# Initial credit on five completion semaphores of the fused attention and FFN block, with the waits on them rebased, and one added wait in the row-maximum loop

A Trainium2 kernel in raw Bass, reviewed for correctness before it was run.

## The reference

~~~python
import numpy as np
import jax
import jax.numpy as jnp
def _softmax(x, axis=-1):
    return jax.nn.softmax(x, axis=axis)
def _gelu(x):
    return jax.nn.gelu(x, approximate=True)
def _silu(x):
    return jax.nn.silu(x)
def _sigmoid(x):
    return jax.nn.sigmoid(x)
def _layernorm(x, axis=-1, eps=1e-05):
    m = jnp.mean(x, axis=axis, keepdims=True)
    v = jnp.var(x, axis=axis, keepdims=True)
    return (x - m) / jnp.sqrt(v + eps)
def _scatter_add(tgt, idx, src, axis=0):
    return tgt.at[idx].add(src)
def _segment_sum(src, seg, n):
    return jax.ops.segment_sum(src, seg, n)
kernel_name = 'mk_seq_preln_d1_jaxref_r4_848234'
def setup_inputs(seed: int=0):
    np.random.seed(seed)
    _w = jnp.asarray
    def _L0_attn_setup():
        import jax, jax.numpy as jnp
        import numpy as np
        N_EMBD = 256
        N_HEAD = 16
        HEAD_DIM = N_EMBD // N_HEAD
        LATENT_DIM = N_EMBD // 2
        B, T = (4, 512)
        key = jax.random.key(seed)
        ks = jax.random.split(key, 5)
        def init(k, fan_in, fan_out):
            bound = 1.0 / np.sqrt(fan_in)
            return jax.random.uniform(k, (fan_in, fan_out), jnp.float32, -bound, bound)
        return {'x': jax.random.normal(ks[0], (B, T, N_EMBD), jnp.float32), 'Wc_down': init(ks[1], N_EMBD, LATENT_DIM), 'Wq_up': init(ks[2], LATENT_DIM, N_EMBD), 'Wkv_up': init(ks[3], LATENT_DIM, 2 * HEAD_DIM), 'Wc_proj': init(ks[4], N_EMBD, N_EMBD)}
    _L0_attn_in = _L0_attn_setup()
    def _L0_ffn_setup():
        import jax, jax.numpy as jnp
        import numpy as np
        B, S, N_EMBD = (4, 1024, 256)
        HIDDEN = 4 * N_EMBD
        M_BITS_FC = 3
        M_BITS_PROJ = 3
        BLOCK_K = 32
        def block_quant(v, m_bits, bk):
            *lead, K = v.shape
            vb = v.reshape(*lead, K // bk, bk)
            amax = jnp.max(jnp.abs(vb), axis=-1, keepdims=True)
            tiny = jnp.asarray(2.0 ** (-126), v.dtype)
            e = jnp.floor(jnp.log2(jnp.maximum(amax, tiny)))
            scale = jnp.exp2(e - m_bits)
            q = jnp.round(vb / scale) * scale
            q = vb + jax.lax.stop_gradient(q - vb)
            return q.reshape(v.shape)
        def lowprec_linear(x, w, b, m_bits, bk):
            xq = block_quant(x, m_bits, bk)
            wq = block_quant(w, m_bits, bk)
            return jnp.einsum('bsk,nk->bsn', xq, wq) + b
        key = jax.random.key(seed)
        k0, k1, k2 = jax.random.split(key, 3)
        x = jax.random.normal(k0, (B, S, N_EMBD), jnp.float32)
        w_fc = jax.random.normal(k1, (HIDDEN, N_EMBD), jnp.float32) * (1.0 / np.sqrt(N_EMBD))
        b_fc = jnp.zeros((HIDDEN,), jnp.float32)
        w_proj = jax.random.normal(k2, (N_EMBD, HIDDEN), jnp.float32) * (1.0 / np.sqrt(HIDDEN))
        b_proj = jnp.zeros((N_EMBD,), jnp.float32)
        return {'x': x, 'w_fc': w_fc, 'b_fc': b_fc, 'w_proj': w_proj, 'b_proj': b_proj}
    _L0_ffn_in = _L0_ffn_setup()
    _d = {'L0_attn_x': _L0_attn_in['x'], 'L0_attn_Wc_down': _L0_attn_in['Wc_down'], 'L0_attn_Wq_up': _L0_attn_in['Wq_up'], 'L0_attn_Wkv_up': _L0_attn_in['Wkv_up'], 'L0_attn_Wc_proj': _L0_attn_in['Wc_proj'], 'L0_ffn_w_fc': _L0_ffn_in['w_fc'], 'L0_ffn_b_fc': _L0_ffn_in['b_fc'], 'L0_ffn_w_proj': _L0_ffn_in['w_proj'], 'L0_ffn_b_proj': _L0_ffn_in['b_proj']}
    _x0 = _d['L0_attn_x']
    _d['L0_attn_x'] = jax.random.normal(jax.random.fold_in(jax.random.key(seed), 1), (8, 1024, 256), dtype=_x0.dtype)
    del _x0
    return _d
def reference(L0_attn_x, L0_attn_Wc_down, L0_attn_Wq_up, L0_attn_Wkv_up, L0_attn_Wc_proj, L0_ffn_w_fc, L0_ffn_b_fc, L0_ffn_w_proj, L0_ffn_b_proj):
    def _L0_attn_ref(x, Wc_down, Wq_up, Wkv_up, Wc_proj):
        import jax, jax.numpy as jnp
        import numpy as np
        N_EMBD = 256
        N_HEAD = 16
        HEAD_DIM = N_EMBD // N_HEAD
        LATENT_DIM = N_EMBD // 2
        B, T = (4, 512)
        Bsz, Tlen, C = x.shape
        latent = x @ Wc_down
        q = (latent @ Wq_up).reshape(Bsz, Tlen, N_HEAD, HEAD_DIM)
        kv = latent @ Wkv_up
        k, v = (kv[..., :HEAD_DIM], kv[..., HEAD_DIM:])
        scale = 1.0 / np.sqrt(HEAD_DIM)
        att = jnp.einsum('bthd,bsd->bhts', q, k) * scale
        causal = jnp.tril(jnp.ones((Tlen, Tlen), dtype=bool))
        att = jnp.where(causal[None, None], att, -jnp.inf)
        att = jax.nn.softmax(att, axis=-1)
        y = jnp.einsum('bhts,bsd->bthd', att, v).reshape(Bsz, Tlen, C)
        return y @ Wc_proj
    def _L0_ffn_ref(x, w_fc, b_fc, w_proj, b_proj):
        import jax, jax.numpy as jnp
        import numpy as np
        B, S, N_EMBD = (4, 1024, 256)
        HIDDEN = 4 * N_EMBD
        M_BITS_FC = 3
        M_BITS_PROJ = 3
        BLOCK_K = 32
        def block_quant(v, m_bits, bk):
            *lead, K = v.shape
            vb = v.reshape(*lead, K // bk, bk)
            amax = jnp.max(jnp.abs(vb), axis=-1, keepdims=True)
            tiny = jnp.asarray(2.0 ** (-126), v.dtype)
            e = jnp.floor(jnp.log2(jnp.maximum(amax, tiny)))
            scale = jnp.exp2(e - m_bits)
            q = jnp.round(vb / scale) * scale
            q = vb + jax.lax.stop_gradient(q - vb)
            return q.reshape(v.shape)
        def lowprec_linear(x, w, b, m_bits, bk):
            xq = block_quant(x, m_bits, bk)
            wq = block_quant(w, m_bits, bk)
            return jnp.einsum('bsk,nk->bsn', xq, wq) + b
        h = lowprec_linear(x, w_fc, b_fc, M_BITS_FC, BLOCK_K)
        h = jax.nn.gelu(h, approximate=False)
        return lowprec_linear(h, w_proj, b_proj, M_BITS_PROJ, BLOCK_K)
    x = L0_attn_x
    x = x + _L0_attn_ref(_layernorm(x, axis=-1), L0_attn_Wc_down, L0_attn_Wq_up, L0_attn_Wkv_up, L0_attn_Wc_proj)
    x = x + _L0_ffn_ref(_layernorm(x, axis=-1), L0_ffn_w_fc, L0_ffn_b_fc, L0_ffn_w_proj, L0_ffn_b_proj)
    return x
_drawn_inputs = setup_inputs
def setup_inputs(seed=0):
    import zlib
    import numpy as np
    out = dict(_drawn_inputs(seed))
    spreads = {'L0_ffn_b_fc': (0.0, 0.1), 'L0_ffn_b_proj': (0.0, 0.1)}
    factors = {}
    for name, (base, spread) in spreads.items():
        noise = np.random.default_rng([zlib.crc32(name.encode()), seed]).standard_normal(out[name].shape)
        drawn = base * np.exp(spread * noise) if base else spread * noise
        out[name] = jnp.asarray(drawn.astype(out[name].dtype))
    for name, factor in factors.items():
        out[name] = (out[name] * factor).astype(out[name].dtype)
    return out
~~~

## The kernel before

This version passed the check below.

Parts that the change does not touch are left out, as marked.

~~~python
from contextlib import ExitStack
import concourse.bass as bass
from concourse import mybir
F32 = mybir.dt.float32
BF16 = mybir.dt.bfloat16
I32 = mybir.dt.int32
ALU = mybir.AluOpType
ACT = mybir.ActivationFunctionType
AX = mybir.AxisListType
P = 128
B, T, C = 8, 1024, 256
H, D = 16, 16
F = 1024
NT = T // P
CHUNK = 512
NCH = T // CHUNK
KC = C // P
KF = F // P
BLK = 32
MBITS = 3
GROUP = 4
NG = H // GROUP
SCALE = 1.0 / float(D) ** 0.5
EPS = 1e-5
SAFE_SCORE = 80.0
SAFE_PRODUCT = 0.95 * SAFE_SCORE / (D * SCALE)
PAIRS = [(0, 0), (0, 1), (1, 0), (0, 2), (1, 1), (2, 0)]
NP_ = len(PAIRS)
MAXROW = NP_ * D
KROWS = MAXROW + 3
EXP_MASK = 0x7F800000
HALF_BIT = 0x00400000
ROUND = float(2 ** (23 - MBITS))
P_SLOTS = 5
LAG = 3
def attention_tiles():
    tiles, units = [], []
    for g in range(NG):
        for c in range(NCH):
            for kb in range((c + 1) * CHUNK // P):
                q0 = max(kb * P, c * CHUNK)
                w = (c + 1) * CHUNK - q0
                per = 2 if w > 256 else 4
                for h0 in range(0, GROUP, per):
                    tiles.append(dict(g=g, c=c, kb=kb, heads=list(range(h0, h0 + per)), q0=q0, w=w,
                                      step=512 if w > 256 else w, diag=kb * P >= c * CHUNK, unit=len(units)))
                units.append(dict(g=g, c=c, kb=kb, first=kb == 0, last=kb == (c + 1) * CHUNK // P - 1,
                                  tiles=[n for n, t in enumerate(tiles) if t["unit"] == len(units)]))
    return tiles, units
TILES, UNITS = attention_tiles()
NTILE, NUNIT = len(TILES), len(UNITS)
DIAGS = [n for n, t in enumerate(TILES) if t["diag"]]
NYACC = NG * NCH
PV_AT = [u["tiles"][-1] + LAG for u in UNITS]
Y_AT = [PV_AT[n] for n, u in enumerate(UNITS) if u["last"]]
PROJECT = [("T", 0, 0), ("T", 0, 1), ("LAT", 0), ("Q", 0, 0), ("Q", 0, 1), ("K", 0), ("V", 0),
           ("T", 1, 0), ("T", 1, 1), ("LAT", 1), ("Q", 1, 0), ("Q", 1, 1), ("K", 1), ("V", 1), ("FLAG",)]
PROJECT_AT = dict(zip(PROJECT, [14, 15, 17, 19, 20, 23, 24, 31, 33, 36, 39, 42, 45, 48, 58]))
FEED = [("PROJ", t) for t in range(NT // 2)] + [("XT", u) for u in range(2)]
FEED += [x for j in range(NT) for x in (("HT", j), ("F2", j))]
FEED_AT = dict(zip(FEED, [8, 9, 10, 11, 21, 22] + [x for j in range(NT) for x in (30 + 6 * j, 33 + 6 * j)]))
FFN1_AT = 25
QUANT_X_AT = [18, 19]
QUANT_H_AT = [27 + 6 * j for j in range(NT)]
# ... lines 65 to 67 left out
RECIP_AT = [Y_AT[3] + 3, Y_AT[7] + 3]
AMAX_AT = 53
N_PROJECT, N_FEED = len(PROJECT), len(FEED)
# ... lines 71 to 78 left out
def hold(eng, sem, tick, value):
    wait(eng, sem, value)
    eng.sem_inc(tick, 1)
def block_kernel(nc, x, wc_down, wq_up, wkv_up, wc_proj, w_fc, b_fc, w_proj, b_proj, out):
    ctx = ExitStack()
    with ctx:
        def sb(name, shape, dt):
            return ctx.enter_context(nc.sbuf_tensor(name, shape, dt))
        def psum(name, shape, dt=F32):
            return ctx.enter_context(nc.psum_tensor(name, shape, dt))
        def sem(name):
            return ctx.enter_context(nc.semaphore(name))
# ... lines 91 to 133 left out
        h = sb("h", [P, NT, F], F32)
        hq = sb("hq", [P, 2, F], BF16)
        hq_t = sb("hq_t", [P, 2, KF, P], BF16)
        h_exp = sb("h_exp", [P, 2, F // BLK], F32)
        s_copy = xn_t[:, :, :].rearrange("p k t -> p (k t)")
        neg_max = sb("neg_max", [P, NT, H], F32)
# ... lines 140 to 158 left out
        recip_done = sem("recip_done"); yn_done = sem("yn_done")
        x1_in = sem("x1_in"); fd_mm = sem("fd_mm"); fd_read = sem("fd_read"); ln2_stats = sem("ln2_stats")
        ln2_mv = sem("ln2_mv"); ln2_rstd = sem("ln2_rstd"); xn2_done = sem("xn2_done"); xq_done = sem("xq_done")
        ffn1_mm = sem("ffn1_mm"); gelu_done = sem("gelu_done"); hq_done = sem("hq_done"); out_done = sem("out_done")
        rm_mm = sem("rm_mm"); rm_read = sem("rm_read"); rm_max = sem("rm_max"); rm_split = sem("rm_split")
        rm_tr = sem("rm_tr"); rm_rows = sem("rm_rows"); rm_in = sem("rm_in")
        pool_tick = sem("pool_tick"); dve_tick = sem("dve_tick"); sp_tick = sem("sp_tick"); pe_tick = sem("pe_tick")
        NRM = NT * H
        RM_IN = 3 * H * 16
        Q_IN = (NP_ * GROUP + 1) * 16
        K_IN = NP_ * 16
        Y_IN = 2 * GROUP * 16
# ... lines 171 to 174 left out
        w_fc_q = probs[:, 0, :].bitcast(BF16)
        w_proj_q = probs[:, 1, :].bitcast(BF16)
        bias_row = y_t[0:1, :, :].rearrange("p k t -> p (k t)")[:, 0:F + C]
        bias_parts = den[0:1, :, :].rearrange("p k t -> p (k t)").bitcast(BF16)[:, 0:3 * (F + C)].rearrange(
            "p (s n) -> p s n", s=3)
        w_exp = [x_exp[:, :, :].rearrange("p a n -> p (a n)"), h_exp[:, :, :].rearrange("p a n -> p (a n)")]
        def bcast(exps):
            return exps.unsqueeze(2).broadcast_to([P, exps.shape[1], BLK])
        def p_view(t, slot):
            n = len(t["heads"])
            return probs[:, slot, 0:n * t["step"]].rearrange("p (n w) -> p n w", n=n)[:, :, 0:t["w"]]
        block = ctx.enter_context(nc.Block())
        def score_view(t, slot):
            n = len(t["heads"])
            return score[:, slot, 0:n * t["step"]].rearrange("p (n w) -> p n w", n=n)[:, :, 0:t["w"]]
        def run(eng, step):
            step(-1, True, False, False)
            step(0, True, True, False)
            with eng.Fori(1, B - 1) as b:
                step(b, True, True, True)
            step(B - 1, False, True, True)
            step(B, False, False, True)
        @block.sync
        def _(sp):
            sp.dma_start(xa[:, :, :], x_v[0]).then_inc(x_in, 16)
            sp.dma_start(wd[:, :, :], wc_down.rearrange("(k p) n -> p k n", p=P)).then_inc(w_in, 16)
            sp.dma_start(wq[:, :], wq_up).then_inc(w_in, 16)
            sp.dma_start(wkv[:, :], wkv_up).then_inc(w_in, 16)
            sp.dma_start(wc[:, :, :], wc_proj.rearrange("(k p) n -> p k n", p=P)).then_inc(w_in, 16)
            sp.dma_start(w_fc_raw, w_fc.rearrange("(t p) k -> p t k", p=P)).then_inc(ffw_in, 16)
            sp.dma_start(w_proj_raw, w_proj.rearrange("(t p) k -> p t k", p=P)).then_inc(ffw_in, 16)
            sp.dma_start(bias_row[0:1, 0:F], b_fc.rearrange("(a n) -> a n", a=1)).then_inc(bias_in, 16)
            sp.dma_start(bias_row[0:1, F:F + C], b_proj.rearrange("(a n) -> a n", a=1)).then_inc(bias_in, 16)
            sp.wait_ge(bias_split, 5)
            sp.wait_ge(const_ready, 1)
            for s in range(3):
                sp.dma_start(bias3[s:s + 1, :], bias_parts[0:1, s, :]).then_inc(bias3_in, 16)
            def spread_queries(c, g):
                m = g * GROUP // 8
                hold(sp, q_lo, sp_tick, c * 8 + 2 * (2 + m) + 2)
                wait(sp, s_mm, c * NTILE - NTILE + (g + 1) * NTILE // NG)
                for i, (a, _) in enumerate(PAIRS):
                    for hh in range(g * GROUP, (g + 1) * GROUP):
                        r = hh % 8 * D
                        sp.dma_start(q_rows[i * D:(i + 1) * D, hh, :], qs[r:r + D, m, a, :]).then_inc(q_in[g], 16)
                sp.dma_start(q_rows[MAXROW:KROWS, g * GROUP:(g + 1) * GROUP, :],
                             zero_rows[:, :].unsqueeze(1).broadcast_to([3, GROUP, T])).then_inc(q_in[g], 16)
            def spread_keys(c):
                wait(sp, k_lo, c * 4 + 4)
# ... lines 224 to 226 left out
            def gather_y(b, g):
                wait(sp, y_read, b * NYACC + 2 * g + 2)
                if g == 0:
                    wait(sp, fd_mm, b * N_FEED - N_FEED + NT // 2)
                for j in range(GROUP):
                    r, m = (g * GROUP + j) % 8 * D, (g * GROUP + j) // 8
                    for dst, r0 in ((y_t, 32 * j), (den, 32 * j + D)):
                        sp.dma_start(dst[r:r + D, m, :], y_raw[r0:r0 + D, g % 2, :]).then_inc(y_in[g % 2], 16)
            def step(b, project, attend, feed):
                if attend:
                    hold(sp, flag_done, sp_tick, 3 * b + 3)
                    flag = sp.value_load(safe[0:1, 0:1], min_val=0, max_val=1)
                    with sp.If(flag > 0):
                        sp.sem_inc(rm_in, RM_IN)
                if project and attend:
                    wait(sp, pj_mm, b * N_PROJECT + PROJECT.index(("T", 1, 1)) + 1)
                    sp.dma_start(xa[:, :, :], x_v[b + 1]).then_inc(x_in, 16)
                if feed:
                    gather_y(b - 1, NG - 1)
                if attend:
                    spread_queries(b, NG - 1)
                    with sp.If(flag < 1):
                        row_maxima(b)
                if feed:
                    wait(sp, out_done, 16 * b - 16)
                    sp.dma_start(x1[:, :, :], x_v[b - 1]).then_inc(x1_in, 16)
                if attend:
                    gather_y(b, 0)
                    gather_y(b, 1)
                if project:
                    spread_keys(b + 1)
                    spread_queries(b + 1, 0)
                    spread_queries(b + 1, 1)
                if attend:
                    gather_y(b, 2)
                if project:
                    spread_queries(b + 1, 2)
                if feed:
                    wait(sp, fd_read, b * N_FEED)
                    sp.dma_start(out_v[b - 1], x1[:, :, :]).then_inc(out_done, 16)
            def row_maxima(b):
                for g in range(NG):
                    wait(sp, q_in[g], (b + 1) * Q_IN)
                wait(sp, rm_rows, b + 1)
                for s in range(3):
                    for hh in range(H):
                        sp.dma_start(q_rows[MAXROW + s:MAXROW + s + 1, hh, :],
                                     nm_t[s * H + hh:s * H + hh + 1, :]).then_inc(rm_in, 16)
            run(sp, step)
            sp.wait_ge(out_done, 16 * B)
        @block.gpsimd
        def _(pool):
            gp = nc.gpsimd
            gp.memset(ident_f[:, :], 0.0).then_inc(pool_const, 1)
            gp.memset(ident_b[:, :], 0.0).then_inc(pool_const, 1)
            gp.memset(future[:, :], 0.0).then_inc(pool_const, 1)
            gp.memset(ones3[:, :], 0.0).then_inc(pool_const, 1)
            gp.memset(neg_half[:, :], -0.5)
            gp.memset(zero_rows[:, :], 0.0)
            gp.memset(amax[:, :], 0.0)
            gp.memset(v_ones[:, :, :], 1.0)
            gp.memset(bias3[:, :], 0.0).then_inc(pool_const, 1)
            pool.wait_ge(pool_const, 5)
            for m in (ident_f, ident_b):
                gp.affine_select(out=m[:, :], in_=m[:, :], compare_op=ALU.not_equal, fill=1.0, base=0,
                                 pattern=[[-1, P]], channel_multiplier=1)
            gp.affine_select(out=future[:, :], in_=future[:, :], compare_op=ALU.is_ge, fill=-3e38, base=0,
                             pattern=[[-1, P]], channel_multiplier=1)
            gp.memset(ones3[0:3, :], 1.0).then_inc(const_ready, 1)
            def mask(b, n):
                t = TILES[n]
                hold(pool, exp_done, pool_tick, b * NTILE + n + 1)
                v = p_view(t, n % P_SLOTS)[:, :, 0:P]
                gp.affine_select(out=v, in_=v, compare_op=ALU.is_ge, fill=0.0, base=0,
# ... lines 301 to 316 left out
            def project_piece(c, piece):
                done = c * N_PROJECT + PROJECT.index(piece) + 1
                if piece[0] == "Q":
                    _, u, m = piece
# ... lines 321 to 330 left out
            def step(b, project, attend, feed):
                for s in range(NTILE):
                    if project:
                        if s == NORM1_AT[0]:
                            inverse_deviation(mv, rstd, ln1_mv, ln1_rstd, b + 1)
                        if s in NORM1_AT:
                            i = NORM1_AT.index(s)
                            normalise(xa, xa, mv, rstd, ln1_rstd, xn_done, b + 1, [2 * i, 2 * i + 1])
                        for piece in at(PROJECT_AT, s):
                            project_piece(b + 1, piece)
                    if feed:
                        if s == NORM2_AT[0]:
                            inverse_deviation(mv2, rstd2, ln2_mv, ln2_rstd, b - 1)
                        if s in NORM2_AT:
                            i = NORM2_AT.index(s)
                            normalise(xn2, x1, mv2, rstd2, ln2_rstd, xn2_done, b - 1, [2 * i, 2 * i + 1])
                    for m in range(KC):
                        if attend and RECIP_AT[m] == s:
                            scale_outputs(b, m)
                        if feed and RECIP_AT[m] - NTILE == s:
                            scale_outputs(b - 1, m)
                    if attend and TILES[s]["diag"]:
                        mask(b, s)
            run(pool, step)
        @block.scalar
        def _(act):
            def exp_tile(b, n, slot):
                t = TILES[n]
                wait(act, s_mm, b * NTILE + n + 1)
                before = n - P_SLOTS
                unit = TILES[before]["unit"] - NUNIT * (before < 0)
                wait(act, pv_done, b * NUNIT + unit + 1)
                nc.scalar.activation(p_view(t, n % P_SLOTS), score_view(t, slot), ACT.Exp, scale=SCALE).then_inc(exp_done, 1)
            def gelu_tile(a, j, slot):
                wait(act, ffn1_mm, a * NT + j + 1)
                wait(act, hq_done, a * 4 * NT)
                nc.scalar.activation(h[:, j, :], score[:, slot, :], ACT.Gelu).then_inc(gelu_done, 1)
            act.wait_ge(w_ready, 2)
            def step(b, project, attend, feed):
                for pos, (kind, n) in enumerate(ring(attend, feed)):
                    if kind == "S":
                        exp_tile(b, n, pos % 2)
                    else:
                        gelu_tile(b - 1, n, pos % 2)
            run(act, step)
        @block.vector
        def _(dve):
            v = nc.vector
            def exponents(exps, src, done, count):
                v.tensor_reduce(exps, src, AX.X, ALU.max, apply_absolute_value=True).then_inc(done, 1)
                wait(dve, done, count + 1)
                bits = exps.bitcast(I32)
                v.tensor_scalar(bits, bits, EXP_MASK, HALF_BIT, op0=ALU.bitwise_and, op1=ALU.bitwise_or).then_inc(done, 1)
                wait(dve, done, count + 2)
                v.scalar_tensor_tensor(src, bcast(exps), ROUND, src, op0=ALU.mult, op1=ALU.add).then_inc(done, 1)
            def quantise(dst, exps, src, done, count):
                exponents(exps, src, done, count)
                wait(dve, done, count + 3)
                v.scalar_tensor_tensor(dst, bcast(exps), -ROUND, src, op0=ALU.mult, op1=ALU.add).then_inc(done, 1)
            def blocks(ap):
                return ap.rearrange("p (n k) -> p n k", k=BLK)
            v.memset(k_rows[MAXROW:KROWS, :], 1.0).then_inc(ones_ready, 1)
            dve.wait_ge(ffw_in, 32)
            quantise(blocks(w_fc_q), w_exp[0], blocks(h[:, 0:2, :].rearrange("p a k -> p (a k)")), wquant, 0)
            quantise(blocks(w_proj_q), w_exp[1], blocks(h[:, 2:4, :].rearrange("p a k -> p (a k)")), wquant, 4)
            dve.wait_ge(bias_in, 32)
            for i in range(3):
                v.tensor_copy(bias_parts[0:1, i, :], bias_row[0:1, :]).then_inc(bias_split, 1)
                dve.wait_ge(bias_split, 2 * i + 1)
                if i < 2:
                    v.tensor_tensor(bias_row[0:1, :], bias_row[0:1, :], bias_parts[0:1, i, :], op=ALU.subtract).then_inc(bias_split, 1)
                    dve.wait_ge(bias_split, 2 * i + 2)
            dve.wait_ge(w_tr, 1)
            v.tensor_copy(w_fc_t[:, :, :].rearrange("p k n -> p (k n)"), score_b[0]).then_inc(w_ready, 1)
            dve.wait_ge(w_tr, 2)
            v.tensor_copy(w_proj_t[:, :, :].rearrange("p k n -> p (k n)"), score_b[1]).then_inc(w_ready, 1)
            def row_maxima(b):
                for qb in range(NT):
                    with dve.Fori(0, H) as hh:
                        unit = b * NRM + qb * H + hh
                        dve.wait_ge(rm_mm, unit + 1)
                        if qb:
                            v.tensor_copy(s_copy[:, 0:qb * P], score[:, 0, 0:qb * P])
                        v.tensor_tensor(s_copy[:, qb * P:qb * P + P], score[:, 0, qb * P:qb * P + P], future[:, :],
                                        op=ALU.add).then_inc(rm_read, 1)
                        dve.wait_ge(rm_read, unit + 1)
                        v.tensor_reduce(neg_max[:, qb, bass.ds(hh, 1)], s_copy[:, 0:qb * P + P], AX.X, ALU.max,
                                        negate=True).then_inc(rm_max, 1)
                wait(dve, rm_max, b * NRM + NRM)
                v.tensor_copy(nm_parts[:, :, 0, :], neg_max[:, :, :]).then_inc(rm_split, 1)
                wait(dve, rm_split, 5 * b + 1)
                v.tensor_tensor(nm_rest[:, :, :], neg_max[:, :, :], nm_parts[:, :, 0, :], op=ALU.subtract).then_inc(rm_split, 1)
                wait(dve, rm_split, 5 * b + 2)
                v.tensor_copy(nm_parts[:, :, 1, :], nm_rest[:, :, :]).then_inc(rm_split, 1)
                wait(dve, rm_split, 5 * b + 3)
                v.tensor_tensor(nm_rest[:, :, :], nm_rest[:, :, :], nm_parts[:, :, 1, :], op=ALU.subtract).then_inc(rm_split, 1)
                wait(dve, rm_split, 5 * b + 4)
                v.tensor_copy(nm_parts[:, :, 2, :], nm_rest[:, :, :]).then_inc(rm_split, 1)
                wait(dve, rm_tr, b + 1)
                v.tensor_copy(nm_t[:, :], score_b[1][0:3 * H, 0:T]).then_inc(rm_rows, 1)
            def no_row_maxima(b):
                dve.sem_inc(rm_read, NRM)
                dve.sem_inc(rm_max, NRM)
                dve.sem_inc(rm_split, 5)
                dve.sem_inc(rm_rows, 1)
            def first_parts(parts, rest, src, hi, hi_at):
                v.tensor_copy(parts, src).then_inc(hi, 1)
                wait(dve, hi, hi_at + 1)
                v.tensor_tensor(rest, src, parts, op=ALU.subtract).then_inc(pj_read, 1)
            def project_piece(c, piece):
                wait(dve, pj_mm, c * N_PROJECT + PROJECT.index(piece) + 1)
                kind = piece[0]
                if kind == "T":
# ... lines 444 to 454 left out
                    u = piece[1]
                    wait(dve, k_in, c * K_IN)
                    wait(dve, k_lo, c * 4 + 2 * u)
                    first_parts(ks[:, 0, u * CHUNK:(u + 1) * CHUNK], k_rest[:, :], pj[0:D, :], k_hi, c * 2 + u)
                elif kind == "V":
                    u = piece[1]
                    v.tensor_copy(v_next[:, 4 * u:4 * u + 4, :],
                                  pj[:, 0:4 * D].rearrange("p (j d) -> p j d", d=D)).then_inc(pj_read, 1)
                else:
                    v.tensor_reduce(bound[0:1, 0:2], pj[0:1, 0:2 * P].rearrange("a (n p) -> a n p", n=2), AX.X,
                                    ALU.max).then_inc(pj_read, 1)
                    wait(dve, pj_read, c * N_PROJECT + N_PROJECT)
                    v.tensor_tensor(bound[0:1, 2:3], bound[0:1, 0:1], bound[0:1, 1:2], op=ALU.mult).then_inc(flag_done, 1)
                    wait(dve, flag_done, 3 * c + 1)
                    v.tensor_scalar(bound[0:1, 3:4], bound[0:1, 2:3], SAFE_PRODUCT, None, op0=ALU.is_le).then_inc(flag_done, 1)
                    wait(dve, flag_done, 3 * c + 2)
                    v.tensor_copy(safe[0:1, 0:1], bound[0:1, 3:4]).then_inc(flag_done, 1)
            def feed_piece(a, piece):
                wait(dve, fd_mm, a * N_FEED + FEED.index(piece) + 1)
                kind, n = piece
                if kind == "PROJ":
                    wait(dve, x1_in, a * 16 + 16)
                    two = x1[:, 2 * n:2 * n + 2, :]
                    v.tensor_tensor(two, fd[:, :].rearrange("p (j c) -> p j c", c=C), two, op=ALU.add).then_inc(fd_read, 1)
                    wait(dve, fd_read, a * N_FEED + FEED.index(piece) + 1)
                    for j in (2 * n, 2 * n + 1):
                        v.bn_stats(stats2[:, j, :], x1[:, j, :]).then_inc(ln2_stats, 1)
                    if n == NT // 2 - 1:
                        hold(dve, ln2_stats, dve_tick, a * NT + NT)
                        for j in range(NT):
                            v.bn_aggr(mv2[:, j, :], stats2[:, j, :]).then_inc(ln2_mv, 1)
                elif kind == "XT":
                    v.tensor_copy(xq_t[:, :, n * CHUNK:(n + 1) * CHUNK],
                                  fd_b.rearrange("p (k t) -> p k t", k=KC)).then_inc(fd_read, 1)
                elif kind == "HT":
                    v.tensor_copy(hq_t[:, n % 2, :, :], fd_b.rearrange("p (k t) -> p k t", k=KF)).then_inc(fd_read, 1)
                else:
                    v.tensor_tensor(x1[:, n, :], fd[:, 0:C], x1[:, n, :], op=ALU.add).then_inc(fd_read, 1)
            def quantise_x(a, u):
                wait(dve, xn2_done, a * NT + 4 * u + 4)
                half = slice(4 * u, 4 * u + 4)
                quantise(blocks(xq[:, half, :].rearrange("p j c -> p (j c)")), x_exp[:, u, :],
                         blocks(xn2[:, half, :].rearrange("p j c -> p (j c)")), xq_done, a * 8 + 4 * u)
            def quantise_h(a, j):
                wait(dve, gelu_done, a * NT + j + 1)
                if j >= 2:
                    wait(dve, fd_mm, a * N_FEED + FEED.index(("HT", j - 2)) + 1)
                quantise(blocks(hq[:, j % 2, :]), h_exp[:, j % 2, :], blocks(h[:, j, :]), hq_done, (a * NT + j) * 4)
            def copy_y(b, n):
                u = UNITS[n]
                e = u["g"] * NCH + u["c"]
                wait(dve, pv_done, b * NUNIT + n + 1)
                wait(dve, y_in[u["g"] % 2], (2 * b + u["g"] // 2) * Y_IN)
                v.tensor_copy(y_raw[:, u["g"] % 2, u["c"] * CHUNK:(u["c"] + 1) * CHUNK], yacc[:, e % 2, :]).then_inc(y_read, 1)
            def reciprocals(b, m):
                for i in range(2):
                    wait(dve, y_in[i], (2 * b + m + 1) * Y_IN)
                v.reciprocal(den[:, m, :], den[:, m, :]).then_inc(recip_done, 1)
            def statistics(c, i):
                wait(dve, x_in, c * 16 + 16)
                for j in (2 * i, 2 * i + 1):
                    v.bn_stats(stats[:, j, :], xa[:, j, :]).then_inc(ln1_stats, 1)
                if i == NT // 2 - 1:
                    hold(dve, ln1_stats, dve_tick, c * NT + NT)
                    for j in range(NT):
                        v.bn_aggr(mv[:, j, :], stats[:, j, :]).then_inc(ln1_mv, 1)
            def largest(c):
                wait(dve, q_hi, c * 4 + 4)
                wait(dve, k_hi, c * 2 + 2)
                v.tensor_reduce(amax[:, 0:1], qs[:, :, 0, :], AX.XY, ALU.max, apply_absolute_value=True).then_inc(amax_done, 1)
                v.tensor_reduce(amax[0:D, 1:2], ks[:, 0, :], AX.X, ALU.max, apply_absolute_value=True).then_inc(amax_done, 1)
            def step(b, project, attend, feed):
# ... lines 527 to 536 left out
                for s in range(NTILE):
# ... lines 538 to 541 left out
                    if project:
                        for piece in at(PROJECT_AT, s):
                            project_piece(b + 1, piece)
                        if s in LN1_AT:
                            statistics(b + 1, LN1_AT.index(s))
                        if s == AMAX_AT:
                            largest(b + 1)
                    if feed:
                        for piece in at(FEED_AT, s):
                            feed_piece(b - 1, piece)
                        if s in QUANT_X_AT:
                            quantise_x(b - 1, QUANT_X_AT.index(s))
                        if s in QUANT_H_AT:
                            quantise_h(b - 1, QUANT_H_AT.index(s))
                    for n, u in enumerate(UNITS):
                        if attend and u["last"] and PV_AT[n] == s:
# ... lines 558 to 567 left out
        def _(pe):
            mm, transpose = nc.tensor.matmul, nc.tensor.transpose
            pe.wait_ge(const_ready, 1)
            pe.wait_ge(wquant, 4)
            for k in range(KC):
                for t in range(KF):
                    last = transpose(score_b[0][:, k * F + t * P:k * F + t * P + P],
                                     w_fc_q[:, t * C + k * P:t * C + k * P + P], ident_b[:, :])
            last.then_inc(w_tr, 1)
            pe.wait_ge(wquant, 8)
            for k in range(KF):
                for t in range(KC):
                    last = transpose(score_b[1][:, k * C + t * P:k * C + t * P + P],
                                     w_proj_q[:, t * F + k * P:t * F + k * P + P], ident_b[:, :])
            last.then_inc(w_tr, 1)
            pe.wait_ge(w_ready, 2)
            pe.wait_ge(ones_ready, 1)
            pe.wait_ge(w_in, 64)
            pe.wait_ge(bias3_in, 48)
            def row_maxima(b):
                for g in range(NG):
                    wait(pe, q_in[g], (b + 1) * Q_IN)
                wait(pe, k_ready, b + 1)
                hold(pe, exp_done, pe_tick, b * NTILE)
                for qb in range(NT):
                    with pe.Fori(0, H) as hh:
                        pe.wait_ge(rm_read, b * NRM + qb * H + hh)
                        nk = qb * P + P
                        for k0 in range(0, nk, CHUNK):
                            k1 = min(nk, k0 + CHUNK)
                            last = mm(score[:, 0, k0:k1], q_rows[0:MAXROW, hh, qb * P:qb * P + P],
                                      k_rows[0:MAXROW, k0:k1], start=True, stop=True)
                        last.then_inc(rm_mm, 1)
                hold(pe, rm_split, pe_tick, 5 * b + 5)
                for qb in range(NT):
                    last = transpose(score_b[1][0:3 * H, qb * P:qb * P + P],
                                     nm_parts[:, qb, :, :].rearrange("p s h -> p (s h)"), ident_b[:, :])
                last.then_inc(rm_tr, 1)
                wait(pe, rm_rows, b + 1)
            def scores(b, n, slot, user):
                t = TILES[n]
                slot_free(b, user)
                if n % (NTILE // NG) == 0:
                    wait(pe, q_in[t["g"]], (b + 1) * Q_IN)
                if n == 0:
                    wait(pe, k_ready, b + 1)
                    wait(pe, rm_in, (b + 1) * RM_IN)
                for i, j in enumerate(t["heads"]):
                    last = mm(score[:, slot, i * t["step"]:i * t["step"] + t["w"]], k_rows[:, t["kb"] * P:t["kb"] * P + P],
                              q_rows[:, t["g"] * GROUP + j, t["q0"]:t["q0"] + t["w"]], start=True, stop=True)
                last.then_inc(s_mm, 1)
# ... lines 619 to 642 left out
            def project_piece(c, piece):
                idx = c * N_PROJECT + PROJECT.index(piece)
                wait(pe, pj_read, idx)
                kind = piece[0]
                if kind == "T":
                    _, u, k = piece
                    wait(pe, xn_done, c * NT + 4 * u + 4)
                    for i in range(4):
                        last = transpose(pj[:, i * P:i * P + P], xa[:, 4 * u + i, k * P:k * P + P], ident_f[:, :])
                elif kind == "LAT":
                    for k in range(KC):
                        last = mm(pj[:, :], wd[:, k, :], xn_t[:, k, :], start=k == 0, stop=k == KC - 1)
                elif kind == "Q":
                    last = mm(pj[:, :], wq[:, piece[2] * P:piece[2] * P + P], lat_t[:, :], start=True, stop=True)
                elif kind == "K":
                    last = mm(pj[0:D, :], wkv[:, 0:D], lat_t[:, :], start=True, stop=True)
                elif kind == "V":
                    for i in range(4):
                        last = mm(pj[:, i * D:i * D + D], lat_t[:, i * P:i * P + P], wkv[:, D:2 * D], start=True, stop=True)
                else:
                    wait(pe, amax_done, 2 * c + 2)
                    for i in range(2):
                        last = mm(pj[0:1, i * P:i * P + P], amax[:, i:i + 1], ident_f[:, :], start=True, stop=True)
                last.then_inc(pj_mm, 1)
            def feed_piece(a, piece):
                wait(pe, fd_read, a * N_FEED + FEED.index(piece))
                kind, n = piece
                if kind == "PROJ":
                    wait(pe, yn_done, 2 * a + 2)
                    for i in range(2):
                        j = 2 * n + i
                        for m in range(KC):
                            last = mm(fd[:, i * C:i * C + C], y_t[:, m, j * P:j * P + P], wc[:, m, :],
                                      start=m == 0, stop=m == KC - 1)
                elif kind == "XT":
                    wait(pe, xq_done, a * 8 + 4 * n + 4)
                    for k in range(KC):
                        for i in range(4):
                            last = transpose(fd_b[:, k * CHUNK + i * P:k * CHUNK + i * P + P],
                                             xq[:, 4 * n + i, k * P:k * P + P], ident_b[:, :])
                elif kind == "HT":
                    wait(pe, hq_done, (a * NT + n) * 4 + 4)
                    for k in range(KF):
                        last = transpose(fd_b[:, k * P:k * P + P], hq[:, n % 2, k * P:k * P + P], ident_b[:, :])
                else:
                    mm(fd[:, 0:C], ones3[:, :], bias3[:, F:F + C], start=True, stop=False)
                    for k in range(KF):
                        last = mm(fd[:, 0:C], hq_t[:, n % 2, k, :], w_proj_t[:, k, :], start=False, stop=k == KF - 1)
                last.then_inc(fd_mm, 1)
            def hidden(b, j, slot, user):
                a = b - 1
                slot_free(b, user)
                wait(pe, fd_read, a * N_FEED + FEED.index(("XT", 1)) + 1)
                for half in range(2):
                    o = score[:, slot, half * CHUNK:(half + 1) * CHUNK]
                    cols = slice(half * CHUNK, (half + 1) * CHUNK)
                    mm(o, ones3[:, :], bias3[:, cols], start=True, stop=False)
                    for k in range(KC):
                        last = mm(o, xq_t[:, k, j * P:j * P + P], w_fc_t[:, k, cols], start=False, stop=k == KC - 1)
                last.then_inc(ffn1_mm, 1)
            def step(b, project, attend, feed):
                if attend:
                    hold(pe, flag_done, pe_tick, 3 * b + 3)
                    flag = pe.value_load(safe[0:1, 0:1], min_val=0, max_val=1)
                    with pe.If(flag < 1):
                        row_maxima(b)
                    with pe.Else():
                        pe.sem_inc(rm_mm, NRM)
                        pe.sem_inc(rm_tr, 1)
                order = ring(attend, feed)
                users = [("S", NTILE - 2 - NTILE), ("S", NTILE - 1 - NTILE)] + order
                pos = {x: i for i, x in enumerate(order)}
                for s in range(NTILE):
                    if attend:
                        i = pos["S", s]
                        scores(b, s, i % 2, users[i])
                    if project:
# ... lines 720 to 734 left out
_INS = ["L0_attn_x", "L0_attn_Wc_down", "L0_attn_Wq_up", "L0_attn_Wkv_up", "L0_attn_Wc_proj",
        "L0_ffn_w_fc", "L0_ffn_b_fc", "L0_ffn_w_proj", "L0_ffn_b_proj"]
def kernel(**inputs):
# ... lines 738 to 743 left out
    for name in _INS:
        a = _np.ascontiguousarray(inputs[name])
        arrays[f"in_{name}"] = a
        args.append(nc.dram_tensor(f"in_{name}", a.shape, _mybir.dt.from_np(a.dtype), kind="ExternalInput").ap())
    args.append(nc.dram_tensor("out_0", (B, T, C), _mybir.dt.float32, kind="ExternalOutput").ap())
# ... lines 749 to 752 left out
~~~

## The change

The change gives `out_done`, `fd_read`, `hq_done`, `rm_read` and `rm_max` a starting credit of `FREE`, so a buffer that begins empty counts as already released. The first user of each buffer then waits for a real increment instead of for zero, and every later threshold moves up by the same constant. The row-maximum loop on the vector engine also gains an explicit wait that the previous reduction has finished with `s_copy` before the next head overwrites it.

~~~diff
--- before.py
+++ after.py
@@ -31,8 +31,9 @@
 EXP_MASK = 0x7F800000
 HALF_BIT = 0x00400000
 ROUND = float(2 ** (23 - MBITS))
 P_SLOTS = 5
+FREE = 1
 LAG = 3
 def attention_tiles():
     tiles, units = [], []
     for g in range(NG):
@@ -195,8 +196,9 @@
             step(B - 1, False, True, True)
             step(B, False, False, True)
         @block.sync
         def _(sp):
+            sp.sem_inc(out_done, FREE)
             sp.dma_start(xa[:, :, :], x_v[0]).then_inc(x_in, 16)
             sp.dma_start(wd[:, :, :], wc_down.rearrange("(k p) n -> p k n", p=P)).then_inc(w_in, 16)
             sp.dma_start(wq[:, :], wq_up).then_inc(w_in, 16)
             sp.dma_start(wkv[:, :], wkv_up).then_inc(w_in, 16)
@@ -247,9 +249,9 @@
                     spread_queries(b, NG - 1)
                     with sp.If(flag < 1):
                         row_maxima(b)
                 if feed:
-                    wait(sp, out_done, 16 * b - 16)
+                    wait(sp, out_done, 16 * b - 16 + FREE)
                     sp.dma_start(x1[:, :, :], x_v[b - 1]).then_inc(x1_in, 16)
                 if attend:
                     gather_y(b, 0)
                     gather_y(b, 1)
@@ -261,9 +263,9 @@
                     gather_y(b, 2)
                 if project:
                     spread_queries(b + 1, 2)
                 if feed:
-                    wait(sp, fd_read, b * N_FEED)
+                    wait(sp, fd_read, b * N_FEED + FREE)
                     sp.dma_start(out_v[b - 1], x1[:, :, :]).then_inc(out_done, 16)
             def row_maxima(b):
                 for g in range(NG):
                     wait(sp, q_in[g], (b + 1) * Q_IN)
@@ -272,9 +274,9 @@
                     for hh in range(H):
                         sp.dma_start(q_rows[MAXROW + s:MAXROW + s + 1, hh, :],
                                      nm_t[s * H + hh:s * H + hh + 1, :]).then_inc(rm_in, 16)
             run(sp, step)
-            sp.wait_ge(out_done, 16 * B)
+            sp.wait_ge(out_done, 16 * B + FREE)
         @block.gpsimd
         def _(pool):
             gp = nc.gpsimd
             gp.memset(ident_f[:, :], 0.0).then_inc(pool_const, 1)
@@ -362,9 +364,9 @@
                 wait(act, pv_done, b * NUNIT + unit + 1)
                 nc.scalar.activation(p_view(t, n % P_SLOTS), score_view(t, slot), ACT.Exp, scale=SCALE).then_inc(exp_done, 1)
             def gelu_tile(a, j, slot):
                 wait(act, ffn1_mm, a * NT + j + 1)
-                wait(act, hq_done, a * 4 * NT)
+                wait(act, hq_done, a * 4 * NT + FREE)
                 nc.scalar.activation(h[:, j, :], score[:, slot, :], ACT.Gelu).then_inc(gelu_done, 1)
             act.wait_ge(w_ready, 2)
             def step(b, project, attend, feed):
                 for pos, (kind, n) in enumerate(ring(attend, feed)):
@@ -388,8 +390,10 @@
                 wait(dve, done, count + 3)
                 v.scalar_tensor_tensor(dst, bcast(exps), -ROUND, src, op0=ALU.mult, op1=ALU.add).then_inc(done, 1)
             def blocks(ap):
                 return ap.rearrange("p (n k) -> p n k", k=BLK)
+            for free in (fd_read, hq_done, rm_read, rm_max):
+                dve.sem_inc(free, FREE)
             v.memset(k_rows[MAXROW:KROWS, :], 1.0).then_inc(ones_ready, 1)
             dve.wait_ge(ffw_in, 32)
             quantise(blocks(w_fc_q), w_exp[0], blocks(h[:, 0:2, :].rearrange("p a k -> p (a k)")), wquant, 0)
             quantise(blocks(w_proj_q), w_exp[1], blocks(h[:, 2:4, :].rearrange("p a k -> p (a k)")), wquant, 4)
@@ -407,17 +411,18 @@
             def row_maxima(b):
                 for qb in range(NT):
                     with dve.Fori(0, H) as hh:
                         unit = b * NRM + qb * H + hh
+                        dve.wait_ge(rm_max, unit + FREE)
                         dve.wait_ge(rm_mm, unit + 1)
                         if qb:
                             v.tensor_copy(s_copy[:, 0:qb * P], score[:, 0, 0:qb * P])
                         v.tensor_tensor(s_copy[:, qb * P:qb * P + P], score[:, 0, qb * P:qb * P + P], future[:, :],
                                         op=ALU.add).then_inc(rm_read, 1)
-                        dve.wait_ge(rm_read, unit + 1)
+                        dve.wait_ge(rm_read, unit + 1 + FREE)
                         v.tensor_reduce(neg_max[:, qb, bass.ds(hh, 1)], s_copy[:, 0:qb * P + P], AX.X, ALU.max,
                                         negate=True).then_inc(rm_max, 1)
-                wait(dve, rm_max, b * NRM + NRM)
+                wait(dve, rm_max, b * NRM + NRM + FREE)
                 v.tensor_copy(nm_parts[:, :, 0, :], neg_max[:, :, :]).then_inc(rm_split, 1)
                 wait(dve, rm_split, 5 * b + 1)
                 v.tensor_tensor(nm_rest[:, :, :], neg_max[:, :, :], nm_parts[:, :, 0, :], op=ALU.subtract).then_inc(rm_split, 1)
                 wait(dve, rm_split, 5 * b + 2)
@@ -475,9 +480,9 @@
                 if kind == "PROJ":
                     wait(dve, x1_in, a * 16 + 16)
                     two = x1[:, 2 * n:2 * n + 2, :]
                     v.tensor_tensor(two, fd[:, :].rearrange("p (j c) -> p j c", c=C), two, op=ALU.add).then_inc(fd_read, 1)
-                    wait(dve, fd_read, a * N_FEED + FEED.index(piece) + 1)
+                    wait(dve, fd_read, a * N_FEED + FEED.index(piece) + 1 + FREE)
                     for j in (2 * n, 2 * n + 1):
                         v.bn_stats(stats2[:, j, :], x1[:, j, :]).then_inc(ln2_stats, 1)
                     if n == NT // 2 - 1:
                         hold(dve, ln2_stats, dve_tick, a * NT + NT)
@@ -498,9 +503,9 @@
             def quantise_h(a, j):
                 wait(dve, gelu_done, a * NT + j + 1)
                 if j >= 2:
                     wait(dve, fd_mm, a * N_FEED + FEED.index(("HT", j - 2)) + 1)
-                quantise(blocks(hq[:, j % 2, :]), h_exp[:, j % 2, :], blocks(h[:, j, :]), hq_done, (a * NT + j) * 4)
+                quantise(blocks(hq[:, j % 2, :]), h_exp[:, j % 2, :], blocks(h[:, j, :]), hq_done, (a * NT + j) * 4 + FREE)
             def copy_y(b, n):
                 u = UNITS[n]
                 e = u["g"] * NCH + u["c"]
                 wait(dve, pv_done, b * NUNIT + n + 1)
@@ -590,9 +595,9 @@
                 wait(pe, k_ready, b + 1)
                 hold(pe, exp_done, pe_tick, b * NTILE)
                 for qb in range(NT):
                     with pe.Fori(0, H) as hh:
-                        pe.wait_ge(rm_read, b * NRM + qb * H + hh)
+                        pe.wait_ge(rm_read, b * NRM + qb * H + hh + FREE)
                         nk = qb * P + P
                         for k0 in range(0, nk, CHUNK):
                             k1 = min(nk, k0 + CHUNK)
                             last = mm(score[:, 0, k0:k1], q_rows[0:MAXROW, hh, qb * P:qb * P + P],
@@ -664,9 +669,9 @@
                     for i in range(2):
                         last = mm(pj[0:1, i * P:i * P + P], amax[:, i:i + 1], ident_f[:, :], start=True, stop=True)
                 last.then_inc(pj_mm, 1)
             def feed_piece(a, piece):
-                wait(pe, fd_read, a * N_FEED + FEED.index(piece))
+                wait(pe, fd_read, a * N_FEED + FEED.index(piece) + FREE)
                 kind, n = piece
                 if kind == "PROJ":
                     wait(pe, yn_done, 2 * a + 2)
                     for i in range(2):
@@ -680,9 +685,9 @@
                         for i in range(4):
                             last = transpose(fd_b[:, k * CHUNK + i * P:k * CHUNK + i * P + P],
                                              xq[:, 4 * n + i, k * P:k * P + P], ident_b[:, :])
                 elif kind == "HT":
-                    wait(pe, hq_done, (a * NT + n) * 4 + 4)
+                    wait(pe, hq_done, (a * NT + n) * 4 + 4 + FREE)
                     for k in range(KF):
                         last = transpose(fd_b[:, k * P:k * P + P], hq[:, n % 2, k * P:k * P + P], ident_b[:, :])
                 else:
                     mm(fd[:, 0:C], ones3[:, :], bias3[:, F:F + C], start=True, stop=False)
@@ -691,9 +696,9 @@
                 last.then_inc(fd_mm, 1)
             def hidden(b, j, slot, user):
                 a = b - 1
                 slot_free(b, user)
-                wait(pe, fd_read, a * N_FEED + FEED.index(("XT", 1)) + 1)
+                wait(pe, fd_read, a * N_FEED + FEED.index(("XT", 1)) + 1 + FREE)
                 for half in range(2):
                     o = score[:, slot, half * CHUNK:(half + 1) * CHUNK]
                     cols = slice(half * CHUNK, (half + 1) * CHUNK)
                     mm(o, ones3[:, :], bias3[:, cols], start=True, stop=False)
~~~

## The check

The check is the build for the chip, then a run in the instruction-level simulator with its race detector on. The run must end, and the outputs must be finite and agree with the reference within bounds. The ways it can end:

A. it passes
B. a data race: two accesses to the same memory (SBUF, PSUM or DRAM) that nothing orders, a PSUM bank conflict among them
C. a semaphore race: a wait that different increments can meet, or an increment or clear that is not ordered with a wait and can change what the wait sees
D. deadlock or hang: instructions wait on each other for ever, whether the build finds the cycle, the simulator stops, or the run times out
E. NaN or inf turns up in an output or on the way
F. wrong values: finite, but they differ from the reference by more than the check allows
G. a read of memory that was never written or still holds another tile's data, or an access out of bounds
H. the build refuses the kernel: no space, an operand or instruction that the hardware rules do not allow, or a check of the builder such as low-precision accumulation
I. the chip stops the program with an error

## The review, before the run

The main risk is a threshold that was not rebased, which would release one increment early, or a credit that never arrives, which would hang. Each semaphore is counted below.

**`fd_read`.** The credit comes from `dve.sem_inc(free, FREE)`, ahead of all other vector work. After that there is one increment per feed piece, with N_FEED = 4 + 2 + 16 = 22.
- PE's `feed_piece` waits for `a*22 + index + 1`, which means every earlier piece has been read. The first wait is for 1, and the credit alone meets it.
- `hidden` waits for `a*22 + 5 + 1 + 1`, so XT 1 has been copied.
- The PROJ wait on DVE is `a*22 + index + 2`, its own add included.
- SP's store waits for `b*22 + 1`. With a = b-1, that is all 22 pieces.
- The next batch cannot increment early. Its PROJ add needs `x1_in`, which SP issues only after its own `fd_read` and `out_done` waits.

**`hq_done`.** There are four increments per tile, 32 per batch.
- `quantise_h` passes `(a*NT+j)*4 + FREE` as `count`. The inner waits `count + 1`, `+ 2` and `+ 3` therefore all move together.
- PE's HT wait is `(a*NT+n)*4 + 4 + FREE`, the fourth step of that tile.
- ACT waits for `a*32 + 1`, so the whole previous batch is quantised before `h` is overwritten. For a = 0 the credit meets it. DVE increments only after `gelu_done`, so there is no cycle.
- The weight and x quantisation use `wquant` and `xq_done`, which carry no credit and whose counts are untouched.

**`out_done`.** SP adds 1, and each store adds 16.
- The load of `x1` at step b waits for `16*(b-1) + 1`: 1 at b = 1, 17 at b = 2. The final wait is 129 = 8*16 + 1.
- At most one store is in flight at each wait, so 17 cannot be reached from a partial completion. The WAR on `x1` stays closed.

**`rm_read` and `rm_max`.** Each has NRM = 128 increments per batch on either branch; `no_row_maxima` adds the same 128.
- At the start of batch b both stand at `128b + 1`.
- The new `dve.wait_ge(rm_max, unit + FREE)` asks for exactly the `unit` earlier reductions. For unit 0 the credit suffices, so the loop does not wait on itself.
- PE waits for `unit + 1`, and DVE's wait after its add is `unit + 2`. The final `rm_max` wait is `128b + 129`. All agree.
- With these inputs q and k have standard deviation near 0.33. The product of their maxima is about 3, against SAFE_PRODUCT = 19, so this branch should only be built and not run.

**Semaphore races.** Each credit and the later increments come from one engine's stream, or from DMAs that the same stream issues. The chain credit, consumer wait, consumer increment, producer wait, next increment also orders them. `sem_inc` was already used on both `dve` and `sp`, and symbolic thresholds in b and hh were already in use.

**Data, shapes, numerics.** No operand, bank, dtype or arithmetic changes. Only waits became equal or stricter, so an uninitialised read, NaN or wrong value would need an early release. None was found in the lines shown.

**Least trusted place.** This is `sp.sem_inc(out_done, FREE)`. The Trainium skill's page "DMA: Bandwidth & Descriptors" advises that a DMA semaphore be dedicated, be zero at first DMA use and be waited on at multiples of 16. Here it starts at 1 and is waited on at 17, 33 and so on. The arithmetic still demands all 16 completions, so this would matter only if the builder or simulator enforces the advice. `rm_in` already mixes `sem_inc` with DMA increments, though in a multiple of 16. A second, smaller doubt is a wait on one of the five semaphores in the omitted lines. The omitted parts (masking, normalising, slot release, PV) appear from their callers to use other semaphores.

Chances: A 88%, B 2%, C 4%, D 2%, E 0.5%, F 1%, G 0.5%, H 1.5%, I 0.5%.

Forecast: A

## The result

The version passed the check.

## An earlier try

An earlier version of this change deadlocked:

~~~text
DeadlockException: Deadlock detected!
simulate(): machine quiescent with 6 timeline(s) still parked — deadlock:
  core 0 I-1136: parked on SemWait { wait: SyncWait { sync_type: semaphore, id: 132, ant_name: Some("exp_done"), wait_mode: sem_ge_reg, wait_value: None, wait_reg: Some("Pool_tmp_1133") }, receive_overhead_ns: 8 }
  core 0 I-3281: parked on SemWait { wait: SyncWait { sync_type: semaphore, id: 152, ant_name: Some("rm_mm"), wait_mode: sem_ge_reg, wait_value: None, wait_reg: Some("DVE_tmp_3277") }, receive_overhead_ns: 7 }
  core 0 I-3283: parked on DeviceAcquire { device: Engine { engine: DVE, component: WAIT_STAGE }, role: OTHER, parts: DeviceParts { mask: 65535, mode: 0 } }
  core 0 I-420: parked on SemWait { wait: SyncWait { sync_type: semaphore, id: 135, ant_name: Some("y_read"), wait_mode: sem_ge_reg, wait_value: None, wait_reg: Some("SP_tmp_417") }, receive_overhead_ns: 0 }
  core 0 I-5523: parked on SemWait { wait: SyncWait { sync_type: semaphore, id: 126, ant_name: Some("q_in3"), wait_mode: sem_ge_reg, wait_value: None, wait_reg: Some("PE_tmp_5517") }, receive_overhead_ns: 12 }
[cut]
~~~

From that version to this one:

~~~diff
--- before.py
+++ after.py
@@ -17,19 +17,19 @@
 KC = C // P
 KF = F // P
 BLK = 32
 MBITS = 3
 GROUP = 4
 NG = H // GROUP
 SCALE = 1.0 / float(D) ** 0.5
 EPS = 1e-5
 SAFE_SCORE = 80.0
-SAFE_PRODUCT = -1.0
+SAFE_PRODUCT = 0.95 * SAFE_SCORE / (D * SCALE)
 PAIRS = [(0, 0), (0, 1), (1, 0), (0, 2), (1, 1), (2, 0)]
 NP_ = len(PAIRS)
 MAXROW = NP_ * D
 KROWS = MAXROW + 3
 EXP_MASK = 0x7F800000
 HALF_BIT = 0x00400000
 ROUND = float(2 ** (23 - MBITS))
 P_SLOTS = 5
 FREE = 1
~~~

## Which parts matter

Each of these was run through the same check:

- the change without its part at lines 251 to 276 (from `wait(sp, out_done, 16 * b - 16)`) of the kernel before: failed with a data race ("RaceCondition: Single-core race (core 0) / WRITE(x1) without proper synchronization with prior op READ(x1) that updates out_done to 17, but this WRITE only waited on out_done >= 0. The prior op is SDMA packets on HWDGE queue of SP (qSPDynamicHW) engines 0,1,2,3,4,5,6,7,8,9,10,11,12,13,14,15 (#364 on engine 0). / Prior Instruction I-680 :  SP DMACopy wait:S[fd_read]>=R[SP_tmp_534] out=[dt.float32@out_0_set:R[SP_tmp_528][[256, 128], [32768, 8], [1, 256]], R64[SP_bcreg1_lo:SP_bcreg1_hi]] in=[dt.float32@x1_set:[[2048, 128], [256, 8], [1, 256]], R64[SP_bcreg1")
- the change without its part at lines 411 to 479 (from `dve.wait_ge(rm_mm, unit + 1)`) of the kernel before: failed with a data race ("RaceCondition: Single-core race (core 0) / READ(x1) without proper synchronization with prior op WRITE(x1) which is DVE instruction #131, but this READ is only synchronized with DVE instructions through #122. / Prior Instruction I-3548 : DVE TensorTensor wait:S[x1_in]>=R[DVE_tmp_3545] out=[dt.float32@x1_set:[[2048, 128], [1, 512]]] in=[dt.float32@fd_set:[[512, 128], [1, 512]], dt.float32@x1_set:[[2048, 128], [1, 512]]] op=AluOpType.add  update:S[fd_read]++1")

## Why

The credits are safe because each threshold shown that used to count real increments moved up by the same `FREE`. Two leave-out runs show what happens where one does not.

**`out_done`.** SP adds 1 before any DMA, and each store adds 16. The reload of `x1` in step b waits for `16 * b - 16 + FREE`: 1 at b = 1, then 17 at b = 2, which is the credit plus all sixteen increments of the first store. With the SP thresholds left as they were, the wait at b = 2 is 16. The credit plus fifteen of the sixteen increments meets that, part-way through the store's increment. That run failed before that wait, with a WRITE(x1) race against the store that "updates out_done to 17": SP's `fd_read` wait was left at `b * N_FEED` too, so the credit and 21 of the 22 pieces released the first store before DVE's last add into `x1`. The message puts the wait at ">= 0"; how the checker gets that number is not shown.

**`fd_read` in the PROJ piece.** DVE's add into `x1` is followed by `bn_stats` on the same data, behind `wait(dve, fd_read, a * N_FEED + FEED.index(piece) + 1 + FREE)`. Without `FREE`, the credit and the earlier pieces meet the wait before the add completes. The second leave-out run failed there: READ(x1) against the DVE TensorTensor that does `S[fd_read]++1`. Same-engine order did not cover it.

**The other `fd_read` waits.** PE's `a * N_FEED + FEED.index(piece) + FREE` counts all earlier pieces. SP's store waits for `b * N_FEED + FREE`, which is all 22 pieces of batch b-1.

**`hq_done`.** `quantise_h` passes `FREE` inside `count`, so its three inner waits move together. PE's HT wait and ACT's GELU wait carry `FREE` too. Leaving these out was not run.

**`rm_read` and `rm_max`.** By count, both stand at 128b + 1 when batch b starts, on either branch. The new wait `unit + FREE` needs exactly the `unit` earlier reductions.

**The earlier try.** It differs only in `SAFE_PRODUCT = -1.0`, which sends every batch through `row_maxima`. Nothing in the printed trace is parked on a credited semaphore; the sixth timeline is cut.

In code order, SP in step b does `gather_y(b - 1, NG - 1)` before `spread_queries(b, NG - 1)`. The gather waits for `y_read` to reach 8b. There are 80 tiles, and the eighth copy of batch b-1 falls at 79 + LAG = 82, so it belongs to position 2 of the next step. PE runs `row_maxima(b)` before that step's tile loop, and there it waits on `q_in[3]`, which SP feeds only after the gather.

So SP waits for a `y_read` increment that lies behind PE's row maxima, and PE waits for the queries that lie behind SP's gather. DVE waits on `rm_mm`, which PE has yet to post. Pool's wait on `exp_done` follows from PE having stopped.

This cycle needs `feed`, hence b of at least 1. It contains none of the changed thresholds, so the kernel before should have it as well (not run). Restoring the constant kept the run off the branch; it did not repair the branch.

**What is not settled.** DVE's call of `row_maxima` and the PV placement are in lines left out, so the cycle is partly read from their callers. By this reading the earlier try got through the row-maximum branch in batch 0. No run shows the branch finishing in a later batch, nor whether the added `rm_max` wait is needed.

## On a chip

The Trainium skill's page "DMA: Bandwidth & Descriptors" says that a DMA semaphore must be 0 at its first DMA use and is to be waited on at multiples of 16. `out_done` starts at 1 and is waited on at 17 and onward, which the simulator accepted and no chip run shows. By the code, inputs that make a batch from 1 onward unsafe would enter the branch that hung in the earlier try, on a chip as well.

## The review in hindsight

The forecast was right, and the per-semaphore counting decided it. The count for SP's store, "that is all 22 pieces", is the point the first leave-out run tests from the other side, with the unmoved `fd_read` threshold of 22; the second does the same for the PROJ wait, described as "its own add included". The doubt about `out_done` starting at 1 did not matter to this check.

There is one real gap. Of the row-maximum loop the review said "For unit 0 the credit suffices, so the loop does not wait on itself", then set the branch aside because 3 is below 19. The range argument agrees with the pass. But the loop's counts were checked only between PE and DVE, not against SP's order.

Placing `gather_y(b - 1, NG - 1)` ahead of `spread_queries(b, NG - 1)`, next to PE's `row_maxima(b)` ahead of its tile loop, would have shown a cycle for b of at least 1. That lies outside this change and this check, but it is a hang in a branch the change edits.

## What to carry to other kernels

When a semaphore gets a starting credit, list every wait on it, on every engine, and move each by the same amount. A threshold left behind can be met early; in the two leave-out runs that was a data race, once between two instructions of one engine. On a DMA semaphore, which the page named above says must be 0 at its first DMA use, a credit of 1 with an unmoved threshold lets fifteen of sixteen completions pass for all. A pass does not show that a branch the inputs do not take can run to its end: trace that branch against the other engines' order on a later trip, where work from the previous trip is still pending.
